# A change to a kernel

A Trainium2 kernel in raw Bass. Each change is traced through the code before it is run; then its result is given, and at the end why.

## The inputs

From the reference program:

~~~python
kernel_name = 'mk_xattn_ffn_d2_seqx_r4_72b4b3'
~~~

The reference program's inputs, by name, type and shape:

~~~text
x: float32 [8, 256, 256]
ctx_1024: float32 [8, 256, 256]
fside_Bx16xSxS2_0: float32 [8, 16, 256, 256]
mask_Bx1xSxS2_ik1: int32 [8, 1, 256, 256]
L0_xattn_W: float32 [256, 256]
L0_xattn_b: float32 [256]
L0_ffn_weight: float32 [256, 256]
L1_xattn_Wq: float32 [256, 256]
L1_xattn_Wk: float32 [256, 256]
L1_xattn_Wv: float32 [256, 256]
L1_xattn_Wo: float32 [256, 256]
L1_xattn_W1: float32 [1024, 256]
L1_xattn_b1: float32 [1024]
L1_xattn_W2: float32 [256, 1024]
L1_xattn_b2: float32 [256]
L1_xattn_g1: float32 [256]
L1_xattn_be1: float32 [256]
L1_xattn_g2: float32 [256]
L1_xattn_be2: float32 [256]
L1_ffn_Wr: float32 [256, 8]
L1_ffn_W1: float32 [8, 256, 1024]
L1_ffn_b1: float32 [8, 1024]
L1_ffn_W2: float32 [8, 1024, 256]
L1_ffn_b2: float32 [8, 256]
~~~

## The kernel

This version passes the check below. Parts that the changes do not touch are left out, as marked.

~~~python
from contextlib import ExitStack
import numpy as np
import concourse.bass as bass
from concourse import mybir
ALU = mybir.AluOpType
ACT = mybir.ActivationFunctionType
AX_X = mybir.AxisListType.X
F32 = mybir.dt.float32
F32R = mybir.dt.float32r
BF16 = mybir.dt.bfloat16
FP16 = mybir.dt.float16
I32 = mybir.dt.int32
U32 = mybir.dt.uint32
P = 128
NB, SEQ, D = 8, 256, 256
H, DK = 16, 16
QT = SEQ // P
DC = D // P
FF = 1024
FC = FF // P
NTILE = NB * QT
E = 8
CAP = max(4, -(-NB * SEQ * 2 // E))
ST = CAP // P
PAIRS = H // 2
UNITS = QT * PAIRS
VW = 3 * DK + 1
EPS = 1e-5
MASKED = -1e30
ROUND = 12582912.0
NBITS = 30
LAG = 2
DIGIT = 3
ROUNDS = NBITS // DIGIT
CANDS = 2 ** DIGIT
A, C = "A", "C"
class Segment:
    def __init__(self, kind, b, base):
        self.kind, self.b, self.base = kind, b, base
def seg_a(b):
    return Segment(A, b, 0 if isinstance(b, int) and b == 0 else b * 32 - 16)
def seg_c(b):
    return Segment(C, b, 240 if isinstance(b, int) and b == NB - 1 else b * 32 + 32)
def wait(eng, sem, value):
    if not (isinstance(value, int) and value <= 0):
        eng.wait_ge(sem, value)
def build(nc, a, out):
    with ExitStack() as ctx:
        def sb(name, shape, dt=F32):
            return ctx.enter_context(nc.sbuf_tensor(name, shape, dt))
        def psum(name, shape=(P, 512), dt=F32):
            return ctx.enter_context(nc.psum_tensor(name, list(shape), dt))
        def sem(name):
            return ctx.enter_context(nc.semaphore(name))
        normed_dram = nc.dram_tensor("normed_dram", [NB * SEQ, D], F32).ap()
# ... lines 56 to 83 left out
        b1e = sb("b1e", [P, E, FC])
        layer_memory = ExitStack()
        def lay(name, shape, dt=F32):
            return layer_memory.enter_context(nc.sbuf_tensor(name, shape, dt))
# ... lines 88 to 97 left out
        neg = lay("neg", [P, 4, 2, SEQ])
# ... lines 99 to 128 left out
        with ExitStack() as start_memory:
            def start(name, shape):
                return start_memory.enter_context(nc.sbuf_tensor(name, shape, F32))
# ... lines 132 to 136 left out
            select_f32 = start("select_f32", [P, 4, P])
        q_stack[C], k_stack[C] = (lay(f"{n}_stack_C", [P, DC, 4, SEQ], F32R) for n in "qk")
        layer_memory.close()
        ones_b, upper_b = sb("ones_b", [P, P], BF16), sb("upper_b", [P, P], BF16)
# ... lines 141 to 165 left out
        xT_h, xT_l = sb("xT_h", [P, DC, CAP], F32R), sb("xT_l", [P, DC, CAP], F32R)
        hid_e = sb("hid_e", [P, 4, CAP])
        hid_h, hid_l = sb("hid_h", [P, FC, CAP], F32R), sb("hid_l", [P, FC, CAP], F32R)
        w1e = sb("w1e", [P, DC, FF])
        w1_h, w1_l = sb("w1_h", [P, DC, FF], F32R), sb("w1_l", [P, DC, FF], F32R)
        w2e = sb("w2e", [P, FC, D])
        w2_h, w2_l = sb("w2_h", [P, FC, D], F32R), sb("w2_l", [P, FC, D], F32R)
        y_e = sb("y_e", [P, ST, D])
        y_g = sb("y_g", [P, ST, D])
        b2e = sb("b2e", [P, E, D])
        ps_s = [psum(f"ps_s{i}") for i in range(2)]
        ps_t = [psum(f"ps_t{i}") for i in range(2)]
        ps_o = [psum(f"ps_o{i}") for i in range(2)]
# ... lines 179 to 191 left out
        o_inv_ready = sem("o_inv_ready")
        o_ready = sem("o_ready")
        ln_bn = {k: sem(f"ln_{k}_bn") for k in "ABCFGR"}
        ln_stats = {k: sem(f"ln_{k}_stats") for k in "ABCFGR"}
        ln_eps = {k: sem(f"ln_{k}_eps") for k in "ABCFGR"}
        ln_rstd = {k: sem(f"ln_{k}_rstd") for k in "ABCFGR"}
        ln_done = {k: sem(f"ln_{k}_done") for k in "ABCFGR"}
        sems = {n: sem(n) for n in (
            "part_h", "part_l", "stack_fill", "stack_out_ac", "stack_out_ve",
            "x_biased", "qa_T", "mask_ready", "va_step", "va_ready",
            "oa_T", "oa_T_copied", "wa_out", "x1_ready",
            "hb_T", "hb_T_copied", "had_out", "q_step", "q_int_ready", "q_int_T", "q_int_T_copied",
            "tern_out", "yq_ready", "x2_ready",
            "k_out", "v_out", "v_copied", "vc_step", "vc_ready",
            "xc_T", "xc_T_copied", "q_out", "xq_kept",
            "oc_T", "oc_T_copied", "wo_out", "y_ready", "yb_ready",
            "z_T", "z_T_copied", "f1_out", "gelu_done", "f2_out", "yf_ready",
            "aff_step", "x3_ready", "xr_T", "xr_T_copied", "logit_out", "logit_ready",
            "stored_x", "stored_n", "const_done", "select_ready", "wb_step", "wb_T", "wb_copied",
            "q_capped", "rt_step", "rt_exp", "rank_step", "rank_count", "sel_out", "slot_out", "slots_ready",
            "onehot_ready", "comp_out", "comp_copied", "idx_ready", "gate_step", "gate_ready",
            "gathered", "xg_T", "xT_c0", "xT_ready", "w1_out", "w1_used", "act_done", "hid_step", "hid_ready", "w2_out", "y_added",
            "w1_hi", "w1_lo", "w2_hi", "w2_lo", "xT_hi",
            "y_gated", "scattered", "flag_ready",
        )}
        S = sems
        def wait_apart(eng, *counts):
            counts = [(x, v if isinstance(v, int) else eng.to_reg(v)) for x, v in counts]
            eng.wait_ge(ld["const"], 16 * N_CONST)
            for x, v in counts:
                wait(eng, x, v)
        def pe_transposes(bank, src, idn, last_sem):
            for c in range(DC):
                for t in range(QT):
                    ins = nc.tensor.matmul(bank[:, (c * QT + t) * P:(c * QT + t + 1) * P],
                                           src[:, t, c * P:(c + 1) * P], idn[:, :],
                                           start=True, stop=True, is_transpose=True)
            ins.then_inc(last_sem, 1)
        def pe_token_major(bank, actT, weight, last_sem):
            for t in range(QT):
                for c in range(DC):
                    ins = nc.tensor.matmul(bank[:, t * D:(t + 1) * D], actT[:, c, t * P:(t + 1) * P],
                                           weight[:, c, :], start=(c == 0), stop=(c == DC - 1))
            ins.then_inc(last_sem, 1)
        def pe_feature_major(bank, actT, weight, last_sem):
            for o in range(DC):
                for c in range(DC):
                    ins = nc.tensor.matmul(bank[:, o * SEQ:(o + 1) * SEQ], weight[:, c, o * P:(o + 1) * P],
                                           actT[:, c, :], start=(c == 0), stop=(c == DC - 1))
            ins.then_inc(last_sem, 1)
        def buffers(kind, b):
            return C if kind == A and isinstance(b, int) and b == 1 else kind
        def mask_of(b):
            return nrm["C"] if isinstance(b, int) and b == 1 else mask_add
        def stack_number(kind, b):
            if kind == A:
                return b * 2 if isinstance(b, int) and b < 2 else b * 4 - 2
            return 30 if isinstance(b, int) and b == NB - 1 else b * 4 + 4
        def stack_bank(j, both):
            return ps_m[0] if both and j % 2 == 1 else ps_m[1]
        def wait_stacked(eng, n, steps):
            wait(eng, S["stack_out_ac"], n * 2 + (steps + 1) // 2)
            wait(eng, S["stack_out_ve"], n * 2 + steps // 2)
        def pe_stack(pe, n, j, which, bank):
            if j == 0:
                wait(pe, S["part_l"], n + 1)
            r = slice(2 * DK * j, 2 * DK * (j + 1))
            first = 0 if which == "q" else 2
            for c in range(DC):
                for i, part in enumerate((part_h, part_l)):
                    ins = nc.tensor.matmul(bank[:, c * SEQ:(c + 1) * SEQ], select[r, first + i, :], part[r, c, :],
                                           start=(i == 0), stop=(i == 1))
            ins.then_inc(S["stack_fill"], 1)
        def unit_heads(u):
            quad, par = divmod(u % PAIRS, 2)
            return [4 * quad + par, 4 * quad + 2 + par]
        def pe_scores(pe, seg, u):
            g = seg.base + u
            qt = u // PAIRS
            if u == 0:
                wait_stacked(pe, stack_number(seg.kind, seg.b) + 1, 4)
            wait(pe, neg_ready, g - 1)
            for i, h in enumerate(unit_heads(u)):
                c, j = divmod(h // 2, 4)
                r = slice(4 * DK * (h % 2), 4 * DK * (h % 2 + 1))
                ins = nc.tensor.matmul(ps_s[u % 2][:, i * SEQ:(i + 1) * SEQ],
                                       q_stack[buffers(seg.kind, seg.b)][r, c, j, qt * P:(qt + 1) * P],
                                       k_stack[buffers(seg.kind, seg.b)][r, c, j, :], start=True, stop=True)
            ins.then_inc(scores_ready, 1)
        def pe_prob_transposes(pe, seg, u):
            g = seg.base + u
            pe.wait_ge(exp_ready, g + 1)
            wait(pe, lo_ready, g - 1)
            for i in range(2):
                for kb in range(QT):
                    ins = nc.tensor.matmul(ps_t[u % 2][:, (i * QT + kb) * P:(i * QT + kb + 1) * P],
                                           probs[:, u % 2, i, kb * P:(kb + 1) * P], ident[:, :],
                                           start=True, stop=True, is_transpose=True)
            ins.then_inc(pt_ready, 1)
        def pe_values(pe, seg, u):
            g = seg.base + u
            half = u % PAIRS // 4
            pe.wait_ge(hi_ready, g + 1)
            pe.wait_ge(lo_ready, g + 1)
            if u == 0:
                wait(pe, S["va_ready"] if seg.kind == A else S["vc_ready"], seg.b + 1)
            if u % 4 == 0:
                wait(pe, o_copied, half_base(seg) + u // 4 - 1)
            for i, h in enumerate(unit_heads(u)):
                col = h % 8 * VW
                n = 0
                for kb in range(QT):
                    for part in (p_hi, p_lo):
                        ins = nc.tensor.matmul(ps_o[half][:, col:col + VW],
                                               part[:, u % 4, (i * QT + kb) * P:(i * QT + kb + 1) * P],
                                               v_parts[buffers(seg.kind, seg.b)][:, kb, h, :],
# ... lines 308 to 370 left out
        def pe_f2(quarter):
            t, half = divmod(quarter, 2)
            for hc in range(half * FC // 2, (half + 1) * FC // 2):
                ins = nc.tensor.matmul(ps_m[0][:, t * D:(t + 1) * D], hidT[:, hc, t * P:(t + 1) * P],
                                       w_2[:, hc, :], start=(hc == 0), stop=(hc == FC - 1))
            if quarter == 3:
                ins.then_inc(S["f2_out"], 1)
        def pe_side2(pe, s, b, rest, prepare, finish):
# ... lines 379 to 398 left out
            if rest:
# ... lines 400 to 416 left out
                if s == 12:
                    pe.wait_ge(S["q_int_ready"], r + 1)
                    for c in range(DC):
                        for t in range(QT):
                            ins = nc.tensor.matmul(ps_m0_bf16(c * QT + t), q_int[:, t, c * P:(c + 1) * P],
                                                   ident_b[:, :], start=True, stop=True, is_transpose=True)
                    ins.then_inc(S["q_int_T"], 1)
# ... lines 424 to 445 left out
        def ps_m0_bf16(i):
            return ps_m[0][:, 0:256].bitcast(BF16)[:, i * P:(i + 1) * P]
        def ve_ln_stats(ve, k, b, src, ready=None):
            wait_apart(ve, *([ready] if ready else []))
            for t in range(QT):
                ins = nc.vector.bn_stats(st6[k][:, t, :], src(t))
            ins.then_inc(ln_bn[k], 1)
            wait_apart(ve, (ln_bn[k], b + 1))
            for t in range(QT):
                ins = nc.vector.bn_aggr(mv[k][:, t, :], st6[k][:, t, :])
            ins.then_inc(ln_stats[k], 1)
        nrm_used = {"A": S["qa_T"], "B": S["hb_T"], "C": S["xc_T"], "F": S["z_T"], "G": S["x3_ready"],
                    "R": S["xr_T"]}
        def ve_ln_apply(ve, k, b, src):
            ve.wait_ge(ln_rstd[k], b + 1)
            wait(ve, nrm_used[k], b)
            for t in range(QT):
                ins = nc.vector.tensor_scalar(nrm[k][:, t, :], src(t), mv[k][:, t, 0:1], rstd[k][:, t:t + 1],
                                              ALU.subtract, ALU.mult)
            ins.then_inc(ln_done[k], 1)
        def xtile(b):
            return lambda t: x_all[:, 2 * b + t, :]
        def xpair(b):
            return x_all[:, bass.ds(2 * b, 2), :]
        def ve_neg_scores(ve, seg, u):
            g = seg.base + u
            qt = u // PAIRS
            ready = []
            if u == 0 and seg.kind == A:
                ready = [(S["mask_ready"], seg.b + 1)]
            if u % PAIRS == 0 and seg.kind == C:
                ready = [(ld[f"bias{qt}"], seg.b * 16 + 16)]
            wait_apart(ve, (scores_ready, g + 1), (exp_ready, g - 3), *ready)
            for i, h in enumerate(unit_heads(u)):
                add = mask_of(seg.b)[:, qt, :] if seg.kind == A else bias_t[qt][:, h, :]
                ins = nc.vector.tensor_tensor_reduce(neg[:, u % 4, i, :], ps_s[u % 2][:, i * SEQ:(i + 1) * SEQ], add,
                                                     -1.0, 3.0e38, ALU.add, ALU.min, neg_max[:, u % 4, i:i + 1])
            ins.then_inc(neg_ready, 1)
        def ve_low_part(ve, seg, u):
            g = seg.base + u
            ve.wait_ge(hi_ready, g + 1)
            wait(ve, pv_done, g - 3)
            nc.vector.tensor_tensor(p_lo[:, u % 4, :], ps_t[u % 2][:, :], p_hi[:, u % 4, :],
                                    ALU.subtract).then_inc(lo_ready, 1)
        def ve_part_low(ve, n, src, scale):
            wait(ve, S["part_h"], n + 1)
            nc.vector.scalar_tensor_tensor(part_l[:, :, :].rearrange("p c q -> p (c q)"), src, scale,
                                           part_h[:, :, :].rearrange("p c q -> p (c q)").bitcast(F32),
                                           ALU.mult, ALU.subtract).then_inc(S["part_l"], 1)
        def ve_stack_copy(ve, n, j, stack, bank):
            ve.wait_ge(S["stack_fill"], n * 4 + j + 1)
            nc.vector.tensor_copy(stack[:, :, j, :], bank[:, :].rearrange("p (c q) -> p c q", c=DC)
                                  ).then_inc(S["stack_out_ve"], 1)
        def ve_side1(ve, s, b, prepare, finish):
            f = b - 1
            if prepare:
                nk, nq = stack_number(C, b), stack_number(C, b) + 1
# ... lines 503 to 515 left out
            if finish:
                if s == 4:
# ... lines 518 to 520 left out
                    nc.vector.tensor_tensor(y_attn[:, :, :], ps_m[0][:, :].rearrange("p (t d) -> p t d", t=QT),
                                            xq_res[:, :, :], ALU.add).then_inc(S["y_ready"], 1)
                    ve_ln_stats(ve, "F", f, lambda t: y_attn[:, t, :], (S["y_ready"], f + 1))
                if s == 5:
                    ve_ln_apply(ve, "F", f, lambda t: y_attn[:, t, :])
        def ve_side2(ve, s, b, rest, prepare, finish):
            r, p, f = b + 1, b + 2, b - 1
            if finish:
                if s == 3:
                    ve.wait_ge(S["f2_out"], f + 1)
                    ve.wait_ge(S["yb_ready"], f + 1)
                    nc.vector.tensor_tensor(y_ffn[:, :, :], ps_m[0][:, :].rearrange("p (t d) -> p t d", t=QT),
                                            y_bias[:, :, :], ALU.add).then_inc(S["yf_ready"], 1)
                    ve_ln_stats(ve, "G", f, lambda t: y_ffn[:, t, :], (S["yf_ready"], f + 1))
                if s == 4:
# ... lines 536 to 541 left out
                if s == 14:
                    ve.wait_ge(S["logit_out"], f + 1)
                    nc.vector.tensor_copy(logits[:, bass.ds(2 * f, 2), :],
                                          ps_m[1][:, 0:QT * E].rearrange("p (t e) -> p t e", t=QT)
                                          ).then_inc(S["logit_ready"], 1)
            if prepare and s in (9, 11):
                ve_stack_copy(ve, stack_number(A, p) + 1, s - 8, q_stack[buffers(A, p)], stack_bank(s - 8, not rest))
            if rest:
                if s == 5:
                    ve.wait_ge(S["wa_out"], r + 1)
                    ve.wait_ge(S["x_biased"], r + 1)
                    nc.vector.tensor_tensor(xpair(r), ps_m[0][:, :].rearrange("p (t d) -> p t d", t=QT),
                                            xpair(r), ALU.add).then_inc(S["x1_ready"], 1)
                    ve_ln_stats(ve, "B", r, xtile(r), (S["x1_ready"], r + 1))
                if s == 6:
# ... lines 557 to 573 left out
                if s == 10:
                    ve.wait_ge(S["q_step"], r * 4 + 4)
                    nc.vector.tensor_scalar(q_rnd[:, :, :], q_rnd[:, :, :], -ROUND, 7.0,
                                            ALU.add, ALU.min).then_inc(S["q_capped"], 1)
                    ve.wait_ge(S["q_capped"], r + 1)
                    wait(ve, S["q_int_T"], r)
# ... lines 580 to 597 left out
        def ve_o_inverse(ve, half, i):
            ve.wait_ge(o_copied, half + 1)
            nc.vector.reciprocal(o_inv[:, i, :, :], o_raw[:, i, :, 3 * DK:VW]).then_inc(o_inv_ready, 1)
        def ac_exp(ac, seg, u):
            g = seg.base + u
            ac.wait_ge(neg_ready, g + 1)
            wait(ac, pt_ready, g - 1)
            for i in range(2):
                ins = nc.scalar.activation(probs[:, u % 2, i, :], neg[:, u % 4, i, :], ACT.Exp,
                                           bias=neg_max[:, u % 4, i:i + 1], scale=-1.0)
            ins.then_inc(exp_ready, 1)
        def ac_high_part(ac, seg, u):
            g = seg.base + u
            ac.wait_ge(pt_ready, g + 1)
            wait(ac, pv_done, g - 3)
            nc.scalar.activation(p_hi[:, u % 4, :], ps_t[u % 2][:, :], ACT.Copy).then_inc(hi_ready, 1)
        def ac_part_high(ac, n, src, scale):
            wait(ac, S["stack_fill"], n * 4)
            nc.scalar.activation(part_h[:, :, :].rearrange("p c q -> p (c q)"), src, ACT.Copy, scale=scale
                                 ).then_inc(S["part_h"], 1)
        def ac_stack_copy(ac, n, j, stack, bank):
            ac.wait_ge(S["stack_fill"], n * 4 + j + 1)
            nc.scalar.copy(stack[:, :, j, :], bank[:, :].rearrange("p (c q) -> p c q", c=DC)
                           ).then_inc(S["stack_out_ac"], 1)
# ... lines 622 to 687 left out
        def ac_o_copy(ac, half, i, units):
            wait(ac, pv_done, units)
            wait(ac, o_ready, half - 1)
            nc.scalar.copy(o_raw[:, i, :, :].rearrange("p h v -> p (h v)"), ps_o[i][:, 0:8 * VW]).then_inc(o_copied, 1)
        def po_rstd(po, k, b):
            wait_apart(po, (ln_stats[k], b + 1))
            nc.gpsimd.tensor_scalar(var_eps[k][:, :], mv[k][:, :, 1], EPS, None, ALU.add).then_inc(ln_eps[k], 1)
            po.wait_ge(ln_eps[k], b + 1)
            nc.gpsimd.tensor_tensor(rstd[k][:, :], var_eps[k][:, :], half_neg[:, :], ALU.pow).then_inc(ln_rstd[k], 1)
# ... lines 697 to 720 left out
        def po_side1(po, s, b, prepare, finish):
# ... lines 722 to 728 left out
            if finish:
                if s == 4:
                    po_rstd(po, "F", f)
                if s == 6:
                    po.wait_ge(ln_done["F"], f + 1)
                    nc.gpsimd.tensor_tensor(y_bias[:, :, :], y_attn[:, :, :], rows[:, 1:2, :].to_broadcast([P, QT, D]),
                                            ALU.add).then_inc(S["yb_ready"], 1)
            if prepare and s == 6:
                ready = ((S["v_copied"], b + 1), (pv_done, seg_c_units(b - 1)))
                po_split_values(po, C, b, ready, S["vc_step"], S["vc_ready"])
        def po_side2(po, s, b, rest, prepare, finish):
            r, p, f = b + 1, b + 2, b - 1
            if finish:
                if s == 3:
                    po_rstd(po, "G", f)
                if s == 4:
# ... lines 745 to 748 left out
                    nc.gpsimd.tensor_tensor(nrm["G"][:, :, :], nrm["G"][:, :, :], rows[:, 3:4, :].to_broadcast([P, QT, D]),
                                            ALU.add).then_inc(S["aff_step"], 1)
                if s == 6:
                    wait(po, S["aff_step"], 2 * f + 2)
                    nc.gpsimd.tensor_tensor(xpair(f), xpair(f), nrm["G"][:, :, :], ALU.add).then_inc(S["x3_ready"], 1)
                if s == 7:
                    po_rstd(po, "R", f)
            if rest:
                if s == 5:
                    po_rstd(po, "B", r)
                if s == 14:
                    po.wait_ge(S["yq_ready"], r + 1)
                    nc.gpsimd.tensor_tensor(xpair(r), xpair(r), y_quant[:, :, :], ALU.add).then_inc(S["x2_ready"], 1)
            if prepare:
                if s == 2:
# ... lines 764 to 774 left out
                if s == 2:
                    po.wait_ge(ld["rows"], 16 * 4)
                    po.wait_ge(ln_done["A"], p + 1)
                    nc.gpsimd.tensor_tensor(xpair(p), xpair(p), rows[:, 0:1, :].to_broadcast([P, QT, D]),
                                            ALU.add).then_inc(S["x_biased"], 1)
        def po_o_normalise(po, half, kind, b, j):
            qt, i = divmod(j, 2)
            po.wait_ge(o_copied, half + 1)
            nc.gpsimd.tensor_tensor(o_sum[:, i, :, :], o_raw[:, i, :, 0:DK], o_raw[:, i, :, DK:2 * DK],
                                    ALU.add).then_inc(o_add1, 1)
            po.wait_ge(o_add1, half + 1)
            nc.gpsimd.tensor_tensor(o_sum[:, i, :, :], o_sum[:, i, :, :], o_raw[:, i, :, 2 * DK:3 * DK],
                                    ALU.add).then_inc(o_add2, 1)
            po.wait_ge(o_add2, half + 1)
            po.wait_ge(o_inv_ready, half + 1)
# ... lines 790 to 800 left out
        def S_half_a(b):
            return b * 8 - 4 if not (isinstance(b, int) and b == 0) else 0
        def S_half_c(b):
            return 60 if isinstance(b, int) and b == NB - 1 else b * 8 + 8
        def seg_a_units(b):
            if isinstance(b, int):
                return 0 if b < 0 else seg_a(b).base + UNITS
            return b * 32
        def seg_c_units(b):
            if isinstance(b, int):
                return seg_c(b).base + UNITS if b >= 0 else seg_a_units(1)
            return b * 32 + 48
        def a_units_before(p):
            return 0 if isinstance(p, int) and p == 1 else seg_a_units(p - 1)
        def half_base(seg):
            return S_half_a(seg.b) if seg.kind == A else S_half_c(seg.b)
        def halves(s, main, prev):
            if s == 1 and prev is not None:
                return half_base(prev) + 3, prev, 3, prev.base + UNITS
            if main is not None and s in (5, 9, 13):
                j = (s - 5) // 4
                return half_base(main) + j, main, j, main.base + 4 * j + 4
            return None
        def walk(main, prev, ahead, nxt, unit_first, unit_slot, tail, half_work, side):
            for s in range(UNITS):
                if main is not None:
                    if s == 0 and not ahead:
                        unit_first(main)
                    unit_slot(main, s, nxt, prev if s < LAG else None)
                elif s == 0 and prev is not None:
                    tail(prev)
                h = halves(s, main, prev)
                if h is not None:
                    half_work(*h)
                side(s)
        def following(main, s, n, nxt):
            if s + n < UNITS:
                return main, s + n
            return (nxt, s + n - UNITS) if nxt is not None else None
        def pe_seg(pe, main, prev, ahead, nxt, side):
            def first(m):
                pe_scores(pe, m, 0)
                pe_scores(pe, m, 1)
            def slot(m, s, nx, pv):
                nu = following(m, s, 2, nx)
                if nu is not None:
                    pe_scores(pe, *nu)
                pe_prob_transposes(pe, m, s)
                if s >= LAG:
                    pe_values(pe, m, s - LAG)
                elif pv is not None:
                    pe_values(pe, pv, UNITS - LAG + s)
            walk(main, prev, ahead, nxt, first, slot, lambda pv: [pe_values(pe, pv, UNITS - LAG + n) for n in range(LAG)],
                 lambda *h: None, side)
        def ve_seg(ve, main, prev, ahead, nxt, side):
            def first(m):
                ve_neg_scores(ve, m, 0)
                ve_neg_scores(ve, m, 1)
            def slot(m, s, nx, pv):
                nu = following(m, s, 2, nx)
                if nu is not None:
                    ve_neg_scores(ve, *nu)
                ve_low_part(ve, m, s)
            walk(main, prev, ahead, nxt, first, slot, lambda pv: None,
                 lambda half, seg, j, units: ve_o_inverse(ve, half, j % 2), side)
        def ac_seg(ac, main, prev, ahead, nxt, side):
            def slot(m, s, nx, pv):
                nu = following(m, s, 1, nx)
                if nu is not None:
                    ac_exp(ac, *nu)
                ac_high_part(ac, m, s)
            walk(main, prev, ahead, nxt, lambda m: ac_exp(ac, m, 0), slot, lambda pv: None,
                 lambda half, seg, j, units: ac_o_copy(ac, half, j % 2, units), side)
        def po_seg(po, main, prev, ahead, nxt, side):
            walk(main, prev, ahead, nxt, lambda m: None, lambda *x: None, lambda pv: None,
                 lambda half, seg, j, units: po_o_normalise(po, half, seg.kind, seg.b, j), side)
        def layers(eng, engine_seg, side1, side2, start):
            def iteration(b, last_a=False):
                nxt_a = None if last_a else seg_a(b + 2)
                engine_seg(eng, seg_a(b + 1), seg_c(b - 1), True, seg_c(b), lambda s: side1(eng, s, b, True, True))
                engine_seg(eng, seg_c(b), seg_a(b + 1), True, nxt_a,
                           lambda s: side2(eng, s, b, True, not last_a, True))
            def start_and_prepare(s):
                start(eng, s)
                side2(eng, s, -1, False, True, False)
# ... lines 886 to 900 left out
        def ve_constants(ve):
            nc.vector.tensor_copy(select[:, :, :], select_f32[:, :, :])
            nc.vector.tensor_copy(ident_b[:, :], ident[:, :]).then_inc(S["select_ready"], 1)
        def ve_start(ve, s):
            done = [(0, 4, 8)[s] if s < 3 else None]
            def step(ins):
                ins.then_inc(S["wb_step"], 1)
                done[0] += 1
                ve.wait_ge(S["wb_step"], done[0])
# ... lines 910 to 923 left out
        N_START = 11
        def pe_start(pe, s):
            if s != 3:
                return
            pe.wait_ge(S["wb_step"], N_START)
            wait_stacked(pe, 1, 4)
            pe_transposes(ps_m[0], w_b_tern, ident, S["wb_T"])
            for c in range(DC):
                ins = nc.tensor.matmul(ps_m[1][:, c * P:(c + 1) * P], w_b_bc[:, c, :], ident[:, :],
                                       start=True, stop=True)
            ins.then_inc(S["wb_T"], 1)
        def ac_start(ac, s):
            if s != 3:
                return
            ac.wait_ge(S["wb_T"], 2)
            nc.scalar.copy(w_b_ternT[:, :, :].rearrange("p c q -> p (c q)"), ps_m[0][:, :]).then_inc(S["wb_copied"], 1)
            nc.scalar.copy(w_b_row[:, :], ps_m[1][:, 0:D]).then_inc(S["wb_copied"], 1)
        def po_start(po):
            nc.gpsimd.memset(half_neg[:, :], -0.5).then_inc(S["const_done"], 1)
            for k in (A, C):
                for t in range(QT):
                    ins = nc.gpsimd.memset(v_parts[k][:, t, :, 3 * DK:VW], 1.0)
            ins.then_inc(S["const_done"], 1)
            po.wait_ge(S["const_done"], 2)
        ps_h = [ps_s[0], ps_s[1], ps_t[0]]
        ps_c = ps_t[1]
        def tok(ap):
            return ap[:, :, :].rearrange("p t e -> p (t e)")
        def every_tile(ap):
            return ap[:, :, :].to_broadcast([P, NTILE, E])
        def every_expert(ap):
            return ap[:, :, :].to_broadcast([P, NTILE, E])
        N_ROUTE = 5 + 6
        def ve_route(ve):
            done = [0]
            def step(ins):
                ins.then_inc(S["rt_step"], 1)
                done[0] += 1
                ve.wait_ge(S["rt_step"], done[0])
# ... lines 963 to 983 left out
        def ac_route(ac):
            ac.wait_ge(S["rt_step"], 2)
            nc.scalar.activation(rt_exp[:, :, :], rt_shift[:, :, :], ACT.Exp).then_inc(S["rt_exp"], 1)
# ... lines 987 to 1012 left out
        def pe_threshold(pe):
            pe.wait_ge(S["rt_step"], N_ROUTE - 1)
            with pe.Fori(0, ROUNDS) as n:
                for t in range(NTILE):
                    if t % (NTILE // 2) == 0:
                        pe.wait_ge(S["flag_ready"], n * 2 + 1 + t // (NTILE // 2))
                    ins = nc.tensor.matmul(ps_m[0][:, 0:(CANDS - 1) * E], ones_b[:, :],
                                           flag[:, t, :, :].rearrange("p k e -> p (k e)"),
                                           start=(t == 0), stop=(t == NTILE - 1))
                ins.then_inc(S["rank_count"], 1)
        def pe_ranks(flags, last_sem):
            nc.tensor.matmul(ps_m[1][:, 0:P], upper_b[:, :], tok(flags), start=True, stop=False)
            for t in range(NTILE - 1):
                rest = NTILE - 1 - t
                ins = nc.tensor.matmul(ps_m[1][:, (t + 1) * E:P].rearrange("p (t e) -> p t e", e=E), ones_b[:, :],
                                       flags[:, t:t + 1, :].to_broadcast([P, rest, E]),
                                       start=False, stop=(rest == 1))
            ins.then_inc(last_sem, 1)
        def ve_slots(ve):
            n0 = 4 * ROUNDS
            done = [n0]
            def step(ins):
                ins.then_inc(S["rank_step"], 1)
                done[0] += 1
                ve.wait_ge(S["rank_step"], done[0])
# ... lines 1038 to 1040 left out
            step(nc.vector.tensor_reduce(count[:, :], ps_m[0][:, 0:P].rearrange("p (t e) -> p e t", t=NTILE),
                                         AX_X, ALU.add))
            step(nc.vector.tensor_scalar(room[:, 0, :], count[:, :], -1.0, float(CAP), ALU.mult, ALU.add))
            step(nc.vector.tensor_tensor(early[:, :, :], ps_m[1][:, 0:P].rearrange("p (t e) -> p t e", e=E),
                                         every_tile(room), ALU.is_lt))
            step(nc.vector.tensor_tensor(tied[:, :, :], early[:, :, :], equal[:, :, :], ALU.mult))
            step(nc.vector.tensor_tensor(chosen[:, :, :], tied[:, :, :], above[:, :, :], ALU.add))
            ve.wait_ge(S["slot_out"], 1)
            step(nc.vector.scalar_tensor_tensor(slot_1[:, :, :].rearrange("p t e -> p (t e)"), ps_m[1][:, 0:P], 1.0,
                                                tok(chosen), ALU.add, ALU.mult))
            nc.vector.tensor_scalar(slot[:, :, :], slot_1[:, :, :], -1.0, None, ALU.add).then_inc(S["slots_ready"], 1)
            ve.wait_ge(S["slots_ready"], 1)
        def pe_slots(pe):
            n0 = 4 * ROUNDS
            pe.wait_ge(S["rank_step"], n0 + 2)
            nc.tensor.matmul(ps_m[0][:, 0:P], ones_b[:, :], tok(above), start=True, stop=True).then_inc(S["sel_out"], 1)
            pe_ranks(equal, S["sel_out"])
            pe.wait_ge(S["rank_step"], n0 + 7)
            pe_ranks(chosen, S["slot_out"])
        def ve_onehot(ve, e):
            wait(ve, S["comp_out"], e)
            for t in range(NTILE):
                ins = nc.vector.tensor_scalar(onehot[:, t, :], iota[:, :], slot[:, t, bass.ds(e, 1)], None, ALU.is_equal)
            ins.then_inc(S["onehot_ready"], 1)
        def ve_slot_tokens(ve, e, par):
            ve.wait_ge(S["comp_out"], e + 1)
            nc.vector.tensor_copy(comp[:, :, :], ps_c[:, 0:ST * 8].rearrange("p (s c) -> p s c", c=8)
                                  ).then_inc(S["comp_copied"], 1)
            ve.wait_ge(S["comp_copied"], e + 1)
            wait(ve, S["scattered"], (e - 1) * 16 * ST)
            nc.vector.scalar_tensor_tensor(idx[par][:, :], comp[:, :, 0], float(P), comp[:, :, 1],
                                           ALU.mult, ALU.add).then_inc(S["idx_ready"], 1)
            nc.vector.tensor_tensor(gate1[:, :], comp[:, :, 2], comp[:, :, 3], ALU.add).then_inc(S["gate_step"], 1)
            ve.wait_ge(S["gate_step"], e + 1)
            nc.vector.tensor_tensor(gate[par][:, :], gate1[:, :], comp[:, :, 4], ALU.add).then_inc(S["gate_ready"], 1)
        def ve_split_tokens(ve, e):
            ve.wait_ge(S["xT_hi"], e + 1)
            for c in range(DC):
                ins = nc.vector.tensor_tensor(xT_l[:, c, :], ps_m[c][:, :], xT_h[:, c, :].bitcast(F32), ALU.subtract)
            ins.then_inc(S["xT_ready"], 1)
        def ve_first(ve):
            ve_onehot(ve, 0)
            ve_slot_tokens(ve, 0, 0)
            ve_onehot(ve, 1)
            ve_split_tokens(ve, 0)
        def ve_expert(ve, e, par, more, more_onehot):
            for hc in range(FC):
                ve.wait_ge(S["act_done"], e * FC + hc + 1)
                if hc == 0:
                    wait(ve, S["w2_out"], 2 * e)
                nc.vector.tensor_copy(hid_h[:, hc, :], hid_e[:, hc % 4, :]).then_inc(S["hid_step"], 1)
                ve.wait_ge(S["hid_step"], e * FC + hc + 1)
                nc.vector.tensor_tensor(hid_l[:, hc, :], hid_e[:, hc % 4, :], hid_h[:, hc, :].bitcast(F32),
                                        ALU.subtract).then_inc(S["hid_ready"], 1)
                if more and hc == 4:
                    ve_slot_tokens(ve, e + 1, 1 - par)
            if more_onehot:
                ve_onehot(ve, e + 2)
            for i in range(2):
                ve.wait_ge(S["w2_out"], 2 * e + i + 1)
                wait(ve, S["y_gated"], 2 * e)
                nc.vector.tensor_tensor(y_e[:, 2 * i:2 * i + 2, :], ps_o[i][:, :].rearrange("p (s d) -> p s d", s=2),
                                        b2e[:, bass.ds(e, 1), :].to_broadcast([P, 2, D]), ALU.add
                                        ).then_inc(S["y_added"], 1)
                if i == 0 and more:
                    ve_split_tokens(ve, e + 1)
        def pe_compact(pe, e):
            pe.wait_ge(S["onehot_ready"], e + 1)
            wait(pe, S["comp_copied"], e)
            for st in range(ST):
                for t in range(NTILE):
                    ins = nc.tensor.matmul(ps_c[:, st * 8:st * 8 + 5], onehot[:, t, st * P:(st + 1) * P],
                                           info[:, t, bass.ds(e, 1), :].rearrange("p o c -> p (o c)"),
                                           start=(t == 0), stop=(t == NTILE - 1))
            ins.then_inc(S["comp_out"], 1)
        def pe_gathered(pe, e):
            pe.wait_ge(S["gathered"], (e + 1) * 16 * ST)
            wait(pe, S["xT_ready"], e)
            for c in range(DC):
                for st in range(ST):
                    ins = nc.tensor.matmul(ps_m[c][:, st * P:(st + 1) * P], xg[:, st, c * P:(c + 1) * P], ident[:, :],
                                           start=True, stop=True, is_transpose=True)
            ins.then_inc(S["xg_T"], 1)
        def pe_expert(pe, e, more):
            pe.wait_ge(S["xT_ready"], e + 1)
            pe.wait_ge(S["w1_lo"], e + 1)
            for hc in range(FC):
                wait(pe, S["act_done"], e * FC + max(hc - 2, 0))
                cols_h = slice(hc * P, (hc + 1) * P)
                n = 0
                for c in range(DC):
                    for w, xT in ((w1_h, xT_h), (w1_h, xT_l), (w1_l, xT_h)):
                        ins = nc.tensor.matmul(ps_h[hc % 3][:, :], w[:, c, cols_h], xT[:, c, :],
                                               start=(n == 0), stop=(n == 3 * DC - 1))
                        n += 1
                ins.then_inc(S["w1_out"], 1)
                if hc == 1 and more:
                    pe_compact(pe, e + 1)
            pe.wait_ge(S["w2_lo"], e + 1)
            for i in range(2):
                if i == 1 and more:
                    pe_gathered(pe, e + 1)
                wait(pe, S["y_added"], 2 * e)
                for st in (2 * i, 2 * i + 1):
                    n = 0
                    for hc in range(FC):
                        if st == 0:
                            pe.wait_ge(S["hid_ready"], e * FC + hc + 1)
                        for hid, w in ((hid_h, w2_h), (hid_h, w2_l), (hid_l, w2_h)):
                            ins = nc.tensor.matmul(ps_o[i][:, (st % 2) * D:(st % 2 + 1) * D],
                                                   hid[:, hc, st * P:(st + 1) * P], w[:, hc, :],
                                                   start=(n == 0), stop=(n == 3 * FC - 1))
                            n += 1
                ins.then_inc(S["w2_out"], 1)
        def ac_split_tokens(ac, e):
            ac.wait_ge(S["xg_T"], e + 1)
            for c in range(DC):
                ins = nc.scalar.copy(xT_h[:, c, :], ps_m[c][:, :])
            ins.then_inc(S["xT_hi"], 1)
        def ac_high_w1(ac, e, parts):
            for n in parts:
                half = slice((n % 2) * 512, (n % 2 + 1) * 512)
                nc.scalar.copy(w1_h[:, n // 2, half], w1e[:, n // 2, half]).then_inc(S["w1_hi"], 1)
        def ac_high_w2(ac, e, n):
            nc.scalar.copy(w2_h[:, 2 * n:2 * n + 2, :], w2e[:, 2 * n:2 * n + 2, :]).then_inc(S["w2_hi"], 1)
        def ac_first(ac):
            wait(ac, ld["w1e"], 16)
            ac_high_w1(ac, 0, range(4))
            ac_split_tokens(ac, 0)
        def ac_expert(ac, e, par, more):
            for hc in range(FC):
                ac.wait_ge(S["w1_out"], e * FC + hc + 1)
                wait(ac, S["hid_ready"], e * FC + max(hc - 3, 0))
                nc.scalar.activation(hid_e[:, hc % 4, :], ps_h[hc % 3][:, :], ACT.Gelu,
                                     bias=b1e[:, bass.ds(e, 1), hc:hc + 1].rearrange("p o c -> p (o c)")
                                     ).then_inc(S["act_done"], 1)
                if hc < 4:
                    if hc == 0:
                        ac.wait_ge(ld["w2e"], 16 * e + 16)
                        wait(ac, S["w2_out"], 2 * e)
                    ac_high_w2(ac, e, hc)
            if more:
                ac.wait_ge(ld["w1e"], 16 * e + 32)
                ac_high_w1(ac, e + 1, range(4))
            ac.wait_ge(S["gate_ready"], e + 1)
            wait(ac, S["scattered"], e * 16 * ST)
            for i in range(2):
                ac.wait_ge(S["y_added"], 2 * e + i + 1)
                for st in (2 * i, 2 * i + 1):
                    ins = nc.scalar.activation(y_g[:, st, :], y_e[:, st, :], ACT.Copy, scale=gate[par][:, st:st + 1])
                ins.then_inc(S["y_gated"], 1)
                if i == 0 and more:
                    ac_split_tokens(ac, e + 1)
        def po_gather(po, e, par):
            wait_apart(po, (S["idx_ready"], e + 1), (S["xg_T"], e))
            for st in range(ST):
                nc.gpsimd.indirect_dma_start(xg[:, st, :], None, normed_dram,
                                             bass.IndirectOffsetOnAxis(ap=idx[par][:, st:st + 1], axis=0)
                                             ).then_inc(S["gathered"], 16)
        def po_low_w1(po, e):
            for n in range(4):
                half = slice((n % 2) * 512, (n % 2 + 1) * 512)
                po.wait_ge(S["w1_hi"], 4 * e + n + 1)
                ins = nc.gpsimd.tensor_tensor(w1_l[:, n // 2, half], w1e[:, n // 2, half],
                                              w1_h[:, n // 2, half].bitcast(F32), ALU.subtract)
            ins.then_inc(S["w1_lo"], 1)
        def po_low_w2(po, e):
            for n in range(4):
                po.wait_ge(S["w2_hi"], 4 * e + n + 1)
                ins = nc.gpsimd.tensor_tensor(w2_l[:, 2 * n:2 * n + 2, :], w2e[:, 2 * n:2 * n + 2, :],
                                              w2_h[:, 2 * n:2 * n + 2, :].bitcast(F32), ALU.subtract)
            ins.then_inc(S["w2_lo"], 1)
        def po_scatter(po, e, par):
            for st in range(ST):
                wait_apart(po, (S["y_gated"], 2 * e + st // 2 + 1), (S["scattered"], e * ST * 16))
                nc.gpsimd.indirect_dma_start(out, bass.IndirectOffsetOnAxis(ap=idx[par][:, st:st + 1], axis=0),
                                             y_g[:, st, :], None, compute_op=ALU.add).then_inc(S["scattered"], 16)
        def po_first(po):
            po_low_w1(po, 0)
            po_gather(po, 0, 0)
        def po_expert(po, e, par, more):
            if more:
                po_low_w2(po, e)
                po_gather(po, e + 1, 1 - par)
                po_low_w1(po, e + 1)
            else:
                po_low_w2(po, e)
            po_scatter(po, e, par)
        def experts(eng, first, one):
            first()
            with eng.Fori(0, E // 2 - 1) as i:
                one(i * 2, 0, True)
                one(i * 2 + 1, 1, True)
            one(E - 2, 0, True)
            one(E - 1, 1, False)
        block = ctx.enter_context(nc.Block())
        @block.sync
        def _(sp):
            def load_a(b):
                if not (isinstance(b, int) and b == 0):
                    wait(sp, S["part_l"], stack_number(A, b - 1) + 1)
                sp.dma_start(ctxT[A][:, :, :], a["ctxT"][b]).then_inc(ld["ctxT_A"], 16)
            def load_va_mask(b):
                wait(sp, S["mask_ready"], b)
                sp.dma_start(mask_int[:, :, :], a["mask"][b]).then_inc(ld["mask"], 16)
                wait(sp, S["va_ready"], b)
                sp.dma_start(v_raw[A][:, :, :], a["ctx"][b]).then_inc(ld["v_A"], 16)
            def load_c(b):
                wait(sp, S["v_out"], b)
                sp.dma_start(ctxT[C][:, :, :], a["ctxT"][b]).then_inc(ld["ctxT_C"], 16)
            def load_bias(b, qt):
                if not (isinstance(b, int) and b == 0):
                    wait(sp, neg_ready, seg_c(b - 1).base + PAIRS * (qt + 1))
                sp.dma_start(bias_t[qt][:, :, :], a["bias"][b][:, qt]).then_inc(ld[f"bias{qt}"], 16)
            def store(f):
                sp.wait_ge(S["x3_ready"], f + 1)
                sp.dma_start(out.rearrange("(b t p) d -> b p t d", p=P, t=QT)[f], xpair(f)).then_inc(S["stored_x"], 16)
                sp.wait_ge(ln_done["R"], f + 1)
                sp.dma_start(normed_dram.rearrange("(b t p) d -> b p t d", p=P, t=QT)[f], nrm["R"][:, :, :]).then_inc(S["stored_n"], 16)
# ... lines 1260 to 1281 left out
            def iteration(b, finish=True, last_a=False):
                if not last_a:
                    load_a(b + 2)
                    load_va_mask(b + 2)
                load_c(b + 1)
                load_bias(b + 1, 0)
                if finish:
                    store(b - 1)
                load_bias(b + 1, 1)
# ... lines 1291 to 1301 left out
            def next_weights(e):
                sp.wait_ge(S["w1_lo"], e + 1)
                sp.dma_start(w1e[:, :, :], a["w1e"][e + 1]).then_inc(ld["w1e"], 16)
                sp.wait_ge(S["w2_lo"], e + 1)
                sp.dma_start(w2e[:, :, :], a["w2e"][e + 1]).then_inc(ld["w2e"], 16)
# ... lines 1307 to 1312 left out
        def _(pe):
            pe.wait_ge(ld["const"], 16 * N_CONST)
            layers(pe, pe_seg, pe_side1, pe_side2, pe_start)
            pe_threshold(pe)
            pe_slots(pe)
            def first():
                pe_compact(pe, 0)
                pe_gathered(pe, 0)
            experts(pe, first, lambda e, par, more: pe_expert(pe, e, more))
        @block.vector
        def _(ve):
            ve.wait_ge(ld["const"], 16 * N_CONST)
            ve_constants(ve)
            layers(ve, ve_seg, ve_side1, ve_side2, ve_start)
            ve_route(ve)
            ve_threshold(ve)
            ve_slots(ve)
            ve.wait_ge(ld["b2e"], 16 * E)
            experts(ve, lambda: ve_first(ve), lambda e, par, more: ve_expert(ve, e, par, more, not isinstance(e, int)))
        @block.scalar
        def _(ac):
            ac.wait_ge(ld["const"], 16 * N_CONST)
            layers(ac, ac_seg, ac_side1, ac_side2, ac_start)
            ac_route(ac)
            experts(ac, lambda: ac_first(ac), lambda e, par, more: ac_expert(ac, e, par, more))
        @block.gpsimd
        def _(po):
            po.wait_ge(ld["const"], 16 * N_CONST)
            po_start(po)
            layers(po, po_seg, po_side1, po_side2, lambda po, s: None)
            po.wait_ge(S["stored_x"], 16 * NB)
            po.wait_ge(S["stored_n"], 16 * NB)
            experts(po, lambda: po_first(po), lambda e, par, more: po_expert(po, e, par, more))
N_CONST, N_WEIGHTS, N_MOE_CONST = 3, 9, 3
TOTAL_UNITS = 2 * NB * UNITS
def kernel(**inputs):
# ... lines 1349 to 1383 left out
    a = {k: nc.dram_tensor(f"in_{k}", v.shape, mybir.dt.from_np(v.dtype), kind="ExternalInput").ap() for k, v in arrays.items()}
    out = nc.dram_tensor("out", [NB * SEQ, D], F32, kind="ExternalOutput").ap()
# ... lines 1386 to 1398 left out
def hadamard(n):
    h = np.ones((1, 1))
    while h.shape[0] < n:
        h = np.block([[h, h], [h, -h]])
    return (h * n ** -0.5).astype(np.float32)
~~~

## The check

Each version is built for the chip and then run in the instruction-level simulator with its race detector on. The run must end, and the outputs must be finite and agree with the reference within bounds. A version can fail by a data race, a semaphore race, a deadlock, NaN or inf, wrong values, a read of memory that it has not written, or a refusal by the build. The simulator fills memory that was never written with NaN and refuses most reads of bytes that still belong to an earlier tile.

## Change 1, to the kernel above

~~~diff
--- before.py
+++ after.py
@@ -263,8 +263,8 @@
                                            start=(i == 0), stop=(i == 1))
             ins.then_inc(S["stack_fill"], 1)
         def unit_heads(u):
-            quad, par = divmod(u % PAIRS, 2)
-            return [4 * quad + par, 4 * quad + 2 + par]
+            n = u % PAIRS
+            return [2 * n, 2 * n + 1]
         def pe_scores(pe, seg, u):
             g = seg.base + u
             qt = u // PAIRS
@@ -274,7 +274,7 @@
             for i, h in enumerate(unit_heads(u)):
                 c, j = divmod(h // 2, 4)
                 r = slice(4 * DK * (h % 2), 4 * DK * (h % 2 + 1))
-                ins = nc.tensor.matmul(ps_s[u % 2][:, i * SEQ:(i + 1) * SEQ],
+                ins = nc.tensor.matmul(ps_s[i][:, (u % 2) * SEQ:(u % 2 + 1) * SEQ],
                                        q_stack[buffers(seg.kind, seg.b)][r, c, j, qt * P:(qt + 1) * P],
                                        k_stack[buffers(seg.kind, seg.b)][r, c, j, :], start=True, stop=True)
             ins.then_inc(scores_ready, 1)
@@ -478,7 +478,7 @@
             wait_apart(ve, (scores_ready, g + 1), (exp_ready, g - 3), *ready)
             for i, h in enumerate(unit_heads(u)):
                 add = mask_of(seg.b)[:, qt, :] if seg.kind == A else bias_t[qt][:, h, :]
-                ins = nc.vector.tensor_tensor_reduce(neg[:, u % 4, i, :], ps_s[u % 2][:, i * SEQ:(i + 1) * SEQ], add,
+                ins = nc.vector.tensor_tensor_reduce(neg[:, u % 4, i, :], ps_s[i][:, (u % 2) * SEQ:(u % 2 + 1) * SEQ], add,
                                                      -1.0, 3.0e38, ALU.add, ALU.min, neg_max[:, u % 4, i:i + 1])
             ins.then_inc(neg_ready, 1)
         def ve_low_part(ve, seg, u):
~~~

### Trace

1. Diff, hunk by hunk.
 - `unit_heads`: unit n = u % 8 now takes heads 2n and 2n+1 instead of two heads of one parity. It is read by `pe_scores`, `pe_values` and `ve_neg_scores`.
 - `pe_scores`: the output moves from `ps_s[u % 2]`, columns by i, to `ps_s[i]`, columns by u % 2.
 - `ve_neg_scores`: the PSUM operand of the read moves in the same way. No semaphore or wait is altered.

2. Do the heads still cover everything once? Before: n=0 gave [0,2], n=1 gave [1,3], n=7 gave [13,15]. After: n=0 gives [0,1], n=3 gives [6,7], n=4 gives [8,9], n=7 gives [14,15]. All 16 heads appear once per query tile. Units 0..3 still hold heads 0..7, so `half = u % PAIRS // 4` and `col = h % 8 * VW` keep every head in its bank and columns. This closes.

3. Are the stack operands right? `c, j = divmod(h // 2, 4)` and `r = slice(4 * DK * (h % 2), ...)`. Heads 2n and 2n+1 share c and j, and take rows 0:64 and 64:128. Head 15 gives h//2=7, c=1, j=3, rows 64:128, inside `[P, DC, 4, SEQ]`. For u == 0 `wait_stacked(..., 4)` covers all four j. Reads are legal and written.

4. Do consumers agree on the index? `ve_neg_scores` reads `ps_s[i][:, (u % 2) * SEQ:...]`, exactly what PE wrote, and adds `bias_t[qt][:, h, :]` with the same h. It writes `neg[:, u % 4, i, :]`; `ac_exp` and `pe_prob_transposes` use i alone, and `pe_values` maps i back with `unit_heads`. Values match head by head.

5. Two row tiles in one unit: head 2n uses rows 0:64, head 2n+1 rows 64:128, so their matmuls may overlap. The Trainium skill's PSUM page forbids different row tiles in one bank at one time. i=0 goes to `ps_s[0]` and i=1 to `ps_s[1]`, so each bank always gets its own row tile from these matmuls. Closed by `ps_s[i]`.

6. `start=True` clears the written bits of the whole bank, including the other unit's columns. Each score is a single matmul with `stop=True`, nothing accumulates on it later, and the data is not cleared. No wrong sum follows.

7. Is overwriting of the same columns ordered? Unit g writes the columns that unit g-2 used. `wait(pe, neg_ready, g - 1)` requires g-1 units read, that is units 0..g-2. Example: g=2 waits for 1, so unit 0 was read. Byte-wise, closed.

8. Is the bank ordered between PE and the Vector engine? Formerly unit g and unit g-1 sat in different banks, and the wait for g-1 left unit g-1's read free to overlap. Now both units use both banks. First trips: `first` issues `pe_scores(pe, m, 0)` and then `pe_scores(pe, m, 1)`. For g=0 the wait is on -1 and for g=1 on 0, both dropped by `wait`. Unit 0 writes `ps_s[0][:, 0:256]` and `ps_s[1][:, 0:256]` and raises scores_ready to 1. Unit 1 then writes columns 256:512 of both banks with no wait on neg_ready. Meanwhile `ve_neg_scores` for u=0 waits scores_ready >= 1 (and mask_ready) and reads `ps_s[0][:, 0:256]`. Nothing orders that read against unit 1's writes.

9. Middle trip: slot s=5 of a segment with base G. PE issues scores for unit 7 after neg_ready >= G+6, meaning units through 5 are read. Unit 6's read waits on scores_ready >= G+7 and exp_ready >= G+3, and may run at that very time. PE's other waits before this point, among them exp_ready in `pe_prob_transposes` of unit 4 and hi/lo of unit 2 in `pe_values`, do not require neg of unit 6. The overlap stays open. At s=14 with a following segment, its unit 0 is scored after unit 14's neg, while unit 15's neg may be reading the same banks. All outputs and reads span 128 partitions, so every quadrant is shared.

10. Does disjointness of columns save it? The skill's PSUM page states that a TensorE write and a VectorE read in one bank and quadrant collide even at disjoint columns, with a hardware error and corrupted reads. So step 8 is a true bank conflict. The omitted middle of `pe_seg`'s neighbour functions is not needed: `pe_scores`, `ve_neg_scores` and both `first` bodies are printed.

11. Weighing: head mapping, operands, column reuse and row tiles close. The single fault is that PE writes unit g while the Vector engine reads unit g-1 in the same bank, unordered from units 0 and 1 onward. No wait cycle is added, since the semaphores and counts are unchanged. The forecast is a data race reported as a PSUM bank conflict on `ps_s`; the remaining doubt is whether timing and the detector expose it.

Verdict before the run: it fails with a data race (chance of passing: 12 in 100).

### Result

The version failed with a data race.

~~~text
PsumBankConflict: PSUM bank conflict (core 0): DVE READ(ps_s0) and the earlier PE WRITE(ps_s0) both use PSUM bank 0, partitions 0-31, and nothing orders them: the earlier instruction is PE instruction #39 and engine DVE is only synchronized with PE instructions through #38.
Prior Instruction I-275 :  PE Matmult out=[dt.float32@ps_s0_set+256:[[512, 128], [1, 256]]] in=[dt.float32r@k_stack_A_set+256:[[2048, 64], [1, 256]], dt.float32r@q_stack_A_set+256:[[2048, 64], [1, 128]]] start_tensor_calc=True stop_tensor_calc=True tile_size=(64, 128) tile_position=(0, 0) 
Current Instruction I-5106 : DVE TENSOR_TENSOR_REDUCE_ADD_MIN wait:S[mask_ready]>=1 out=[dt.float32@neg_set:[[2048, 128], [1, 256]], dt.float32@neg_max_set:[[8, 128], [1, 1]]] in=[dt.float32@ps_s0_set:[[512, 128], [1, 256]], dt.float32@mask_add_set:[[512, 128], [1, 256]], 300000000000000000000000000000000000000, -1] isa_opcode=174 verify=True op_name=TENSOR_TENSOR_REDUCE_ADD_MIN rd1_en=True subdim=0 shape=CustomDveShape.TTSS imm2=0.0 row=1 perf_max=0 stateful=False 
~~~

## Trying a fix

Step 8 found this: PE #39, I-275, is unit 1's write at `ps_s0_set+256`; DVE I-5106, unit 0's read, is synchronized through #38. `pe_scores` must wait for unit g-1's read, since both units now share both banks; moving columns cannot separate them.

~~~diff
--- before.py
+++ after.py
@@ -271,5 +271,5 @@
             if u == 0:
                 wait_stacked(pe, stack_number(seg.kind, seg.b) + 1, 4)
-            wait(pe, neg_ready, g - 1)
+            wait(pe, neg_ready, g)
             for i, h in enumerate(unit_heads(u)):
                 c, j = divmod(h // 2, 4)
~~~

With count g, units 0 to g-1 are read before unit g is written, while `scores_ready` orders the opposite direction. `ve_neg_scores` for unit s+1 sits in slot s-1, before that slot's low part, and PE needs it only in slot s, so the printed waits form no cycle. The main risk is a left-out side step that relied on one more slot of slack; a repeated prior order elsewhere seems unlikely. Chance of passing: 88 in 100.

The patched version passed the check.

The pass confirms that count g in `wait(pe, neg_ready, g - 1)`'s place closes the bank conflict and that the left-out side steps do not deadlock with it; the patched version was not run on a chip. It cures the fault and keeps the head pairing and one row tile per bank. It gives up the overlap of unit g's score matmuls with the read of unit g-1. The printed code shows no second place to mend.

## Why change 1 failed

The rule, from the Trainium skill's PSUM page, is that accesses of two engines to one bank and quadrant need an order between them, even at disjoint columns. Before the change, `ps_s[u % 2]` gave neighbouring units different banks, so a wait that proved unit g-2 read was enough. A chip would be harmed too whenever the accesses overlap: that page measured TensorE writes against VectorE reads as `PSUM_COLLISION` with wrong data.

The trace in hindsight. The forecast of a data race was right, and step 8 decided it. Step 10 rightly dismissed the disjoint columns. The counts of step 9 hold on recount: at s=5, unit 7 waits for neg_ready G+6, so unit 6 may still be unread. The result settles the doubt in step 11 whether the detector exposes the overlap. The message does not name the middle and s=14 cases of step 9; they follow from the printed waits, though parts of the side functions are left out. The patched version's count covers those cases as well, and its pass showed no second fault.

To carry over. When a change spreads one unit's outputs over PSUM banks that alternate units used to own, recheck the reuse wait per bank and quadrant: a wait proving unit g-2 read does not cover a bank that unit g-1 also uses, even at other columns.
